# Overlapping the transposes of the segment sums with their addition on VectorE, and retuning when the expert units and the write-back of kept rows run near the end

A Trainium2 kernel in raw Bass, reviewed for correctness before it was run.

## The reference

~~~python
import numpy as np
import jax
import jax.numpy as jnp
def _softmax(x, axis=-1):
    return jax.nn.softmax(x, axis=axis)
def _gelu(x):
    return jax.nn.gelu(x, approximate=True)
def _silu(x):
    return jax.nn.silu(x)
def _sigmoid(x):
    return jax.nn.sigmoid(x)
def _layernorm(x, axis=-1, eps=1e-05):
    m = jnp.mean(x, axis=axis, keepdims=True)
    v = jnp.var(x, axis=axis, keepdims=True)
    return (x - m) / jnp.sqrt(v + eps)
def _scatter_add(tgt, idx, src, axis=0):
    return tgt.at[idx].add(src)
def _segment_sum(src, seg, n):
    return jax.ops.segment_sum(src, seg, n)
kernel_name = 'mk_gps_d1_gnn_r8_133619'
def setup_inputs(seed: int=0):
    np.random.seed(seed)
    _w = jnp.asarray
    def _rec_inputs():
        import jax
        import jax.numpy as jnp
        _gk = jax.random.key(seed)
        x = -0.0002117 + 1 * jax.random.normal(jax.random.fold_in(_gk, 1), (12500, 256), jnp.float32)
        _s = jax.random.randint(jax.random.fold_in(_gk, 2), (100000,), 0, 12500, jnp.int32)
        _d = jax.random.randint(jax.random.fold_in(_gk, 3), (100000,), 0, 12500, jnp.int32)
        _loop = jnp.arange(12500, dtype=jnp.int32)
        src = jnp.concatenate([_s, _d, _loop])
        dst = jnp.concatenate([_d, _s, _loop])
        _o = jnp.argsort(dst, stable=True)
        src = src[_o]
        dst = dst[_o]
        edge_weight = jax.random.uniform(jax.random.fold_in(_gk, 12), (212500,), jnp.float32, 0.0, 0.03125)
        return (x, src, dst, edge_weight)
    x, src, dst, edge_weight = _rec_inputs()
    def _L0_gnn_setup():
        import jax, jax.numpy as jnp
        import numpy as np
        N_NODES = 12500
        N_EDGES = 400000
        DIM = 256
        LEAKY_SLOPE = 0.2
        EPS = 1e-12
        key = jax.random.key(seed)
        ks = jax.random.split(key, 8)
        embeddings = jax.random.normal(ks[0], (N_NODES, DIM), dtype=jnp.float32)
        edge_src = jax.random.randint(ks[1], (N_EDGES,), 0, N_NODES, dtype=jnp.int32)
        edge_dst = jax.random.randint(ks[2], (N_EDGES,), 0, N_NODES, dtype=jnp.int32)
        edge_val = jax.random.uniform(ks[3], (N_EDGES,), dtype=jnp.float32) / 32.0
        scale = 1.0 / np.sqrt(DIM)
        W1 = jax.random.normal(ks[4], (DIM, DIM), dtype=jnp.float32) * scale
        b1 = jax.random.normal(ks[5], (DIM,), dtype=jnp.float32) * 0.01
        W2 = jax.random.normal(ks[6], (DIM, DIM), dtype=jnp.float32) * scale
        b2 = jax.random.normal(ks[7], (DIM,), dtype=jnp.float32) * 0.01
        return {'embeddings': embeddings, 'edge_src': edge_src, 'edge_dst': edge_dst, 'edge_val': edge_val, 'W1': W1, 'b1': b1, 'W2': W2, 'b2': b2}
    _L0_gnn_all = _L0_gnn_setup()
    _L0_gnn_in = {k: v for k, v in _L0_gnn_all.items() if k in ('W1', 'b1', 'W2', 'b2')}
    del _L0_gnn_all
    def _L0_mix_setup():
        import jax, jax.numpy as jnp
        import numpy as np
        MIDC = 256
        HEADS = 8
        HEADC = MIDC // HEADS
        EPS = 1e-05
        def _ln(x, gamma, beta):
            mu = jnp.mean(x, axis=-1, keepdims=True)
            var = jnp.var(x, axis=-1, keepdims=True)
            return (x - mu) * jax.lax.rsqrt(var + EPS) * gamma + beta
        key = jax.random.key(seed)
        ks = jax.random.split(key, 8)
        B, HW, C = (8, 512, MIDC)
        s = 1.0 / np.sqrt(C)
        return {'x': jax.random.normal(ks[0], (B, HW, C), jnp.float32), 'w_qkv': jax.random.normal(ks[1], (C, 3 * C), jnp.float32) * s, 'b_qkv': jnp.zeros((3 * C,), jnp.float32), 'kln_g': jnp.ones((HEADC,), jnp.float32), 'kln_b': jnp.zeros((HEADC,), jnp.float32), 'vln_g': jnp.ones((HEADC,), jnp.float32), 'vln_b': jnp.zeros((HEADC,), jnp.float32), 'w1': jax.random.normal(ks[2], (C, C), jnp.float32) * s, 'b1': jnp.zeros((C,), jnp.float32), 'w2': jax.random.normal(ks[3], (C, C), jnp.float32) * s, 'b2': jnp.zeros((C,), jnp.float32)}
    _L0_mix_all = _L0_mix_setup()
    _L0_mix_in = {k: v for k, v in _L0_mix_all.items() if k in ('w_qkv', 'b_qkv', 'kln_g', 'kln_b', 'vln_g', 'vln_b', 'w1', 'b1', 'w2', 'b2')}
    del _L0_mix_all
    def _L0_ffn_setup():
        import math
        import jax, jax.numpy as jnp
        import numpy as np
        CAPACITY_FACTOR = 1.25
        key = jax.random.key(seed)
        ks = jax.random.split(key, 5)
        B, L, D, F, E = (8, 1024, 256, 1024, 8)
        h = jax.random.normal(ks[0], (B, L, D), dtype=jnp.float32)
        gate_w = jax.random.normal(ks[1], (D, E), dtype=jnp.float32) * 0.02
        gate_b = jnp.zeros((E,), dtype=jnp.float32)
        w1 = jax.random.normal(ks[2], (E, D, F), dtype=jnp.float32) * (1.0 / math.sqrt(D))
        b1 = jnp.zeros((E, F), dtype=jnp.float32)
        w2 = jax.random.normal(ks[3], (E, F, D), dtype=jnp.float32) * (1.0 / math.sqrt(F))
        b2 = jnp.zeros((E, D), dtype=jnp.float32)
        return {'h': h, 'gate_w': gate_w, 'gate_b': gate_b, 'w1': w1, 'b1': b1, 'w2': w2, 'b2': b2}
    _L0_ffn_all = _L0_ffn_setup()
    _L0_ffn_in = {k: v for k, v in _L0_ffn_all.items() if k in ('gate_w', 'gate_b', 'w1', 'b1', 'w2', 'b2')}
    del _L0_ffn_all
    return {'x': x, 'src': src, 'dst': dst, 'edge_weight': edge_weight, 'L0_gnn_W1': _L0_gnn_in['W1'], 'L0_gnn_b1': _L0_gnn_in['b1'], 'L0_gnn_W2': _L0_gnn_in['W2'], 'L0_gnn_b2': _L0_gnn_in['b2'], 'L0_mix_w_qkv': _L0_mix_in['w_qkv'], 'L0_mix_b_qkv': _L0_mix_in['b_qkv'], 'L0_mix_kln_g': _L0_mix_in['kln_g'], 'L0_mix_kln_b': _L0_mix_in['kln_b'], 'L0_mix_vln_g': _L0_mix_in['vln_g'], 'L0_mix_vln_b': _L0_mix_in['vln_b'], 'L0_mix_w1': _L0_mix_in['w1'], 'L0_mix_b1': _L0_mix_in['b1'], 'L0_mix_w2': _L0_mix_in['w2'], 'L0_mix_b2': _L0_mix_in['b2'], 'L0_ffn_gate_w': _L0_ffn_in['gate_w'], 'L0_ffn_gate_b': _L0_ffn_in['gate_b'], 'L0_ffn_w1': _L0_ffn_in['w1'], 'L0_ffn_b1': _L0_ffn_in['b1'], 'L0_ffn_w2': _L0_ffn_in['w2'], 'L0_ffn_b2': _L0_ffn_in['b2']}
def reference(x, src, dst, edge_weight, L0_gnn_W1, L0_gnn_b1, L0_gnn_W2, L0_gnn_b2, L0_mix_w_qkv, L0_mix_b_qkv, L0_mix_kln_g, L0_mix_kln_b, L0_mix_vln_g, L0_mix_vln_b, L0_mix_w1, L0_mix_b1, L0_mix_w2, L0_mix_b2, L0_ffn_gate_w, L0_ffn_gate_b, L0_ffn_w1, L0_ffn_b1, L0_ffn_w2, L0_ffn_b2):
    import jax
    import jax.numpy as jnp
    def _L0_gnn_ref(embeddings, edge_src, edge_dst, edge_val, W1, b1, W2, b2):
        import jax, jax.numpy as jnp
        import numpy as np
        N_NODES = 12500
        N_EDGES = 400000
        DIM = 256
        LEAKY_SLOPE = 0.2
        EPS = 1e-12
        ego_emb = embeddings @ W1.T + b1
        messages = edge_val[:, None] * embeddings[edge_src]
        neighbor_emb = jax.ops.segment_sum(messages, edge_dst, num_segments=embeddings.shape[0])
        interaction_emb = neighbor_emb * embeddings
        side_emb = (neighbor_emb + interaction_emb) @ W2.T + b2
        out = ego_emb + side_emb
        out = jnp.where(out >= 0, out, LEAKY_SLOPE * out)
        norm = jnp.sqrt(jnp.sum(out * out, axis=1, keepdims=True))
        return out / jnp.maximum(norm, EPS)
    def _L0_mix_ref(x, w_qkv, b_qkv, kln_g, kln_b, vln_g, vln_b, w1, b1, w2, b2):
        import jax, jax.numpy as jnp
        import numpy as np
        MIDC = 256
        HEADS = 8
        HEADC = MIDC // HEADS
        EPS = 1e-05
        def _ln(x, gamma, beta):
            mu = jnp.mean(x, axis=-1, keepdims=True)
            var = jnp.var(x, axis=-1, keepdims=True)
            return (x - mu) * jax.lax.rsqrt(var + EPS) * gamma + beta
        B, HW, C = x.shape
        bias = x
        qkv = (x @ w_qkv + b_qkv).reshape(B, HW, HEADS, 3 * HEADC)
        qkv = qkv.transpose(0, 2, 1, 3)
        q, k, v = jnp.split(qkv, 3, axis=-1)
        k = _ln(k, kln_g, kln_b)
        v = _ln(v, vln_g, vln_b)
        kv = jnp.einsum('bhnd,bhne->bhde', k, v) / HW
        out = jnp.einsum('bhnd,bhde->bhne', q, kv)
        out = out.transpose(0, 2, 1, 3).reshape(B, HW, C)
        ret = out + bias
        h = jax.nn.gelu(ret @ w1 + b1, approximate=False)
        return h @ w2 + b2 + bias
    def _L0_ffn_ref(h, gate_w, gate_b, w1, b1, w2, b2):
        import math
        import jax, jax.numpy as jnp
        import numpy as np
        CAPACITY_FACTOR = 1.25
        B, L, D = h.shape
        E = gate_w.shape[1]
        T = B * L
        C = max(1, math.ceil(CAPACITY_FACTOR * T / E))
        x = h.reshape(T, D)
        logits = x @ gate_w + gate_b
        probs = jax.nn.softmax(logits, axis=-1)
        idx = jnp.argmax(probs, axis=-1)
        prb = jnp.take_along_axis(probs, idx[:, None], axis=1)[:, 0]
        one_hot = jax.nn.one_hot(idx, E, dtype=jnp.float32)
        pos = (jnp.cumsum(one_hot, axis=0) * one_hot).sum(-1).astype(jnp.int32) - 1
        kept = pos < C
        pos_safe = jnp.where(kept, pos, C)
        buf = jnp.zeros((E, C, D), dtype=h.dtype).at[idx, pos_safe].set(x, mode='drop')
        hmid = jax.nn.relu(jnp.einsum('ecd,edf->ecf', buf, w1) + b1[:, None, :])
        ybuf = jnp.einsum('ecf,efd->ecd', hmid, w2) + b2[:, None, :]
        pos_g = jnp.minimum(pos, C - 1)
        y_tok = ybuf[idx, pos_g] * (prb * kept)[:, None]
        y = y_tok.reshape(B, L, D)
        y = jnp.nan_to_num(y, nan=0.0, posinf=10000.0, neginf=-10000.0)
        return y
    xn = _layernorm(x, axis=-1)
    x = x + _L0_gnn_ref(xn, src, dst, edge_weight, L0_gnn_W1, L0_gnn_b1, L0_gnn_W2, L0_gnn_b2) + _L0_mix_ref(xn[None], L0_mix_w_qkv, L0_mix_b_qkv, L0_mix_kln_g, L0_mix_kln_b, L0_mix_vln_g, L0_mix_vln_b, L0_mix_w1, L0_mix_b1, L0_mix_w2, L0_mix_b2)[0]
    x = x + _L0_ffn_ref(_layernorm(x, axis=-1)[None], L0_ffn_gate_w, L0_ffn_gate_b, L0_ffn_w1, L0_ffn_b1, L0_ffn_w2, L0_ffn_b2)[0]
    return x
_drawn_inputs = setup_inputs
def setup_inputs(seed=0):
    import zlib
    import numpy as np
    out = dict(_drawn_inputs(seed))
    spreads = {'L0_mix_b_qkv': (0.0, 0.1),
     'L0_mix_kln_g': (1.0, 0.6),
     'L0_mix_kln_b': (0.0, 0.39),
     'L0_mix_vln_g': (1.0, 0.547),
     'L0_mix_vln_b': (0.0, 0.36),
     'L0_mix_b1': (0.0, 0.1),
     'L0_mix_b2': (0.0, 0.1),
     'L0_ffn_gate_b': (0.0, 0.1),
     'L0_ffn_b1': (0.0, 0.8),
     'L0_ffn_b2': (0.0, 0.8)}
    factors = {'edge_weight': 8.0, 'L0_gnn_b1': 8.0, 'L0_gnn_W2': 8.0, 'L0_gnn_b2': 8.0}
    for name, (base, spread) in spreads.items():
        noise = np.random.default_rng([zlib.crc32(name.encode()), seed]).standard_normal(out[name].shape)
        drawn = base * np.exp(spread * noise) if base else spread * noise
        out[name] = jnp.asarray(drawn.astype(out[name].dtype))
    for name, factor in factors.items():
        out[name] = (out[name] * factor).astype(out[name].dtype)
    return out
~~~

## The kernel before

This version passed the check below.

Parts that the change does not touch are left out, as marked.

~~~python
import math
from contextlib import ExitStack
import concourse.bass as bass
from concourse import mybir
F32 = mybir.dt.float32
F32R = mybir.dt.float32r
I32 = mybir.dt.int32
ALU = mybir.AluOpType
ACT = mybir.ActivationFunctionType
AX = mybir.AxisListType
P = 128
GROUP = 2
SIDE = 4
PC = SIDE * GROUP
LOAD = PC // 2
WIN = 24
COLS = 32
SPAN = (SIDE - 1) * COLS + WIN
MARGIN = 96
STEP = 32
WIDE = 500
EPS = 1e-5
NORM_EPS = 1e-12
LEAKY = 0.2
HEADC = 32
CAPACITY_FACTOR = 1.25
LAP_TILES = 32
UNIT_TILES = 2
def build(nc, x, src, dst, weight, dst_grouped, gnn_w1t, gnn_b1, gnn_w2t, gnn_b2,
          wqt_bq, wkv, bkv, v_gamma, v_beta, k_scale, mix_w1, mix_b1, mix_w2, mix_b2,
          gate_w, gate_b, ffn_first, ffn_w2, ffn_b2, out, edges):
    N, D = x.shape
    H = D // P
    T = -(-N // P)
    CHUNKS = src.shape[1]
    GROUPS = CHUNKS // GROUP
    PAIRS = GROUPS // SIDE
    FILLED = -(-edges // P)
    FILLED_GROUPS = -(-FILLED // GROUP)
    NE = gate_w.shape[1]
    FF = ffn_w2.shape[2] // D * P
    FC = FF // P
    CAP = max(1, math.ceil(CAPACITY_FACTOR * N / NE))
    SLOT_TILES = -(-CAP // P)
    TABLE = NE * SLOT_TILES
    WIDE_WINDOWS = -(-N // WIDE)
    LAP = LAP_TILES * P
    LAPS = -(-T // LAP_TILES)
    LAP_W = LAP + WIN
    UNIT = UNIT_TILES * P
    SLOTS = (N + NE * (P - 1)) // P
    SINGLE_BATCHES = 8
    FLUSH = 2
    RT = 4
    RB = 7
    ACC_W = max(WIDE_WINDOWS * WIDE, T * P, N + WIN) + 100
    TOKENS = 8
    HEADS = D // HEADC
    GP, GJ = dst_grouped.shape[0], dst_grouped.shape[1] // (GROUP * P)
    assert GP * GJ == GROUPS == SIDE * PAIRS and TABLE <= P and D == 2 * P
    assert TABLE == P and SLOTS < P and SLOT_TILES % UNIT_TILES == 0 and SLOT_TILES & SLOT_TILES - 1 == 0
    assert GJ * GROUP * P <= LAP and UNIT_TILES * H * P <= 512 and FC % (2 * UNIT_TILES) == 0
    def rows(t):
        return min(P, N - t * P)
    ctx = ExitStack()
    before_e = ExitStack()
    with ctx:
        def sb(name, shape, dt=F32):
            return ctx.enter_context(nc.sbuf_tensor(name, shape, dt))
        def sem(name):
            return ctx.enter_context(nc.semaphore(name))
        def sems(name, n):
            return [sem(f"{name}{i}") for i in range(n)]
        xn_d = nc.dram_tensor("xn_scratch", [N, D], F32).ap()
        xnt_d = nc.dram_tensor("xnt_scratch", [H, P, T * P], F32).ap()
        h2_d = nc.dram_tensor("h2_scratch", [N, 2 * D], F32).ap()
        ZERO_AT = (T - LAP_TILES) * P
        far_d = nc.dram_tensor("far_scratch", [P, H, ZERO_AT + P], F32).ap()
        BACK_ROWS, BACK_SLOTS = 8, 2
        kept_d = nc.dram_tensor("kept_scratch", [-(-SLOTS // BACK_ROWS), P, BACK_ROWS * D], F32).ap()
        acc = before_e.enter_context(nc.sbuf_tensor("acc", [P, H, ACC_W], F32, side="right"))
# ... lines 82 to 87 left out
        STEPS = -(-GROUPS // STEP)
# ... lines 89 to 95 left out
        ROW_SLOTS = 6 * LOAD
        rows_sb = sb("rows_sb", [P, ROW_SLOTS, D])
        S_SLOTS = 3
        s_sb = sb("s_sb", [P, S_SLOTS, PC, WIN])
        SUM_SLOTS = 2
        sums = sb("sums", [SPAN, SUM_SLOTS, D])
        BA = 7
        stat6 = sb("stat6", [P, 2 * BA, 6])
# ... lines 104 to 130 left out
        CS = 2
# ... lines 132 to 135 left out
        ARENA = 10256
        arena = before_e.enter_context(nc.sbuf_tensor("arena", [P, ARENA], F32, side="right"))
        psum = [ctx.enter_context(nc.psum_tensor(f"bank{i}", [P, 512], F32)) for i in range(8)]
# ... lines 139 to 150 left out
        A_SLOTS = 4
# ... lines 152 to 170 left out
        starts = arena[:, taken[0]:taken[0] + STEPS * STEP].bitcast(I32)
        assert taken[0] >= A_SLOTS * BA * D and taken[0] + STEPS * STEP <= ARENA
        pt_sb = carve(H, D + 1)
        kv_bd = carve(H, P)
        taken[0] = 0
        XS, RS, OS = 4, 3, 4
# ... lines 177 to 195 left out
        WIDE_SLOTS = 2
# ... lines 197 to 209 left out
        EARLY_PAIRS = 8
        EARLY = EARLY_PAIRS * PC
        RAW_PAIRS = 12
        RAW = RAW_PAIRS * PC
        ROW_PAIRS = ROW_SLOTS // PC
        AGAIN_PAIRS = 6
        assert ROW_SLOTS % PC == 0 and EARLY_PAIRS % ROW_PAIRS == ROW_PAIRS - 1 and (ROW_PAIRS - 1) * PC * D >= CHUNKS + GROUPS
        assert RAW_PAIRS == EARLY_PAIRS + ROW_PAIRS + 1 and PC == 4 * H and AGAIN_PAIRS < EARLY_PAIRS
        late_weights = [w[:, h, :] for w in (weff, w2m_sb, w1g_sb, w2g_sb) for h in range(H)]
        early_rows = [behind(h, EARLY // H, D) for h in range(H)]
# ... lines 220 to 241 left out
        YS = 3
# ... lines 243 to 258 left out
        MOST_SLOTS = 22
# ... lines 260 to 284 left out
        s_built, pair_mm, pair_copied = sem("s_built"), sem("pair_mm"), sem("pair_copied")
        pair_turned, grp_added = sem("pair_turned"), sem("grp_added")
        kv_ticked, kv_copied, kv_squared = sem("kv_ticked"), sem("kv_copied"), sem("kv_squared")
        kv_summed, kv_rooted, kv_scaled = sem("kv_summed"), sem("kv_rooted"), sem("kv_scaled")
# ... lines 289 to 318 left out
        NB = len(batches)
        ZERO_PIECES = 8
        ACT_TILES = 6
        early_at = [2, 5, 7, 9] + [NB + e for e in range(RAW_PAIRS - 4)]
        EARLY_DONE = sum(v < NB for v in early_at)
        assert all(a < b for a, b in zip(early_at, early_at[1:])) and early_at[EARLY_DONE - 1] + 1 < NB
        def batch_dmas(tiles, dram, view):
            full = [t for t in tiles if rows(t) == P]
# ... lines 327 to 357 left out
        KV_TICKS, KV_PAIRS, C_STEPS = T + 5, 43 + RAW_PAIRS, 9
        FIRST_KV = RAW_PAIRS + H + 1
# ... lines 360 to 371 left out
        FIRST_C = KV_PAIRS + 3
        side[FIRST_C].append(("tables", 0))
        enters = []
        for t in range(T):
            ready = min((groups_before(t) - 1) // SIDE, PAIRS - 2)
            enters.append(max([FIRST_C + t, ready] + [e + 1 for e in enters[-1:]]))
        dense = [t for t in range(RB, T, RB) if enters[t] == FIRST_C + t]
        ends = dense + list(range(T - RB, dense[-1] + RT - 1, -RT))[::-1] + [T]
        routes = [range(a, b) for a, b in zip([0] + ends, ends) if a < b]
        assert T > 3 and all(len(v) <= RB for v in routes)
        chosen_at = [enters[v[-1]] + C_STEPS - 1 for v in routes]
        rank_at = [p + (1 if p >= PAIRS else 2) for p in chosen_at]
        build_at, slots_at = [], []
        for b, tiles in enumerate(routes):
            for i, t in enumerate(tiles):
                build_at.append(max([rank_at[b] + (i // RT if b < len(routes) - 1 else 0)] + build_at[-1:]))
            slots_at.append(build_at[-1] + rank_at[b] - chosen_at[b])
            assert not b or rank_at[b] > slots_at[b - 1]
        SINGLE_FROM = len(routes) - SINGLE_BATCHES
        def tiles_after(b):
# ... lines 392 to 403 left out
        K = len(units)
        batch_of = [b for b, _, _ in units]
        def size(k):
            return units[k][2]
# ... lines 408 to 425 left out
        LAST = len(routes) - 1
        FINAL = [k for k in range(K) if batch_of[k] == LAST]
        SKIPS = FINAL[4:]
        assert len(FINAL) % 2 == 0 and LAST in queued
        def small_steps(p, at_end):
            found = []
            for b in range(len(routes)):
                if (chosen_at[b] >= PAIRS) == at_end:
                    if rank_at[b] == p:
                        found.append(("rank", b))
                    if slots_at[b] == p and b in queued:
                        found.append(("slots", b))
            return found if at_end else early_steps(p) + found
        def early_steps(p):
            found = [("logit", t) for t, e in enumerate(enters) if e + 8 == p]
            for b in range(len(routes)):
                if chosen_at[b] + 1 == p:
                    found.append(("sums", b))
            tiles = [t for t in range(T) if build_at[t] + 1 == p]
            if tiles:
                found.append(("table", tiles))
            return found
        def groups_to(p):
            return sum(1 for i in range(FIRST_C, p + 1) for at_end in (False, True)
                       if (i < p or not at_end) and small_steps(i, at_end))
        last_c = slots_at[-1]
        for p in range(FIRST_C, last_c + 1):
            at_place(p).append(("early", p))
            at_place(p).append(("late", p))
        PE_PLACE, PE_EXPERT, PE_TURN = 10.0, 3.3, 0.9
        PE_STEP = {1: 1.2, 3: 3.0, 7: 0.5, 8: 0.7}
        e_ticks = [(k, j) for k in range(K + 1) for j in range(1, ticks(k) + 1)]
        first_tick = [n for n, (k, j) in enumerate(e_ticks) if j == 1]
        last_tick = [first_tick[k] + ticks(k) - 1 for k in range(K)]
        sums_at = [p + 1 for p in chosen_at]
        def most_ticks(p):
            return 2 if p < PAIRS - 3 or p == sums_at[-1] else PAIRS < p < sums_at[-1]
        e_place, time, p = [], 0.0, FIRST_C
        wanted_at = [slots_at[b] + (4 if slots_at[b] + 4 < PAIRS else 2) for b in batch_of]
        for k, j in e_ticks:
            cost = PE_EXPERT + PE_TURN * (j == 1)
            if j == 1 and k < K:
                wanted = wanted_at[k]
            while True:
                if p > last_c:
                    if e_place and e_place[-1] == p:
                        p += 1
                        continue
                    if j == 1 and k < K and p < wanted:
                        p += 1
                        continue
                    break
                if (j > 1 or k == K or p >= wanted) and time >= cost and e_place.count(p) < most_ticks(p):
                    time -= cost
                    break
                p += 1
                time = min(time, PE_PLACE / 2)
                time += PE_PLACE - (1.9 if p < PAIRS else 0.0)
                time -= sum(v for s_, v in PE_STEP.items() if p - s_ in enters)
            e_place.append(p)
        for n, (k, j) in enumerate(e_ticks):
            here = at_place(e_place[n])
            after = next((i for i, v in enumerate(here) if v == ("late", e_place[n])), len(here))
            if e_place[n] == sums_at[-1] and ("unit", n - 1) not in here:
                here.insert(0, ("unit", n))
            elif e_place[n] >= PAIRS or ("unit", n - 1) in here or after == len(here):
                here.append(("unit", n))
            else:
                here.insert(after, ("unit", n))
        for p in range(PAIRS, last_c + 1):
            side[p].append(("end", p))
        PLACES = len(side)
        def place_of(k, j):
            return e_place[first_tick[k] + j - 1]
        turn_first, turn_ahead = {}, {}
        for k in range(K):
            if k and e_place[last_tick[k - 1]] >= wanted_at[k]:
                turn_ahead[last_tick[k - 1]] = k
            else:
                turn_first[first_tick[k]] = k
        turn_place = {k: e_place[n] for v in (turn_first, turn_ahead) for n, k in v.items()}
        def done_place(k):
            return e_place[last_tick[k] + FLUSH]
        w1_at, w2_at, gather_at, scatter_at = ([[] for _ in range(PLACES)] for _ in range(4))
        for k in range(K):
            known = slots_at[batch_of[k]] + 1
            w1_at[max([known] + [place_of(k - 1, 1)] * (k > 1))].append(k)
            w2_at[max([known] + [place_of(k - 1, 2)] * (k > 1))].append(k)
            lag = wanted_at[k] - slots_at[batch_of[k]] - 1
            ahead = 1 if turn_place[k] < PAIRS + 2 else 3
            asked = max(known - 1 + lag, turn_place[k] - ahead)
            if wanted_at[k] >= PAIRS:
                asked = max(asked, PAIRS)
            assert asked <= turn_place[k]
            gather_at[asked].append(k)
            scatter_at[min(done_place(k) + 1, PLACES - 1)].append(k)
        kept = [k for p in range(PAIRS - 1) for k in scatter_at[p]]
        assert kept == list(range(len(kept)))
        kept_tiles = sum(size(k) for k in kept)
        keep_at = [[k for k in v if k < len(kept)] for v in scatter_at]
        scatter_at = [[k for k in v if k >= len(kept)] for v in scatter_at]
        backs = [range(a, min(a + BACK_ROWS, kept_tiles)) for a in range(0, kept_tiles, BACK_ROWS)]
        keepers = [[k for k in kept if set(columns_of(k)) & set(v)] for v in backs]
        quiet = [p for p in range(PAIRS + 1, last_c + 1) for _ in range(4)]
        tail = [place_of(k, 1) for k in range(K) if place_of(k, 1) > last_c + 4][:-1]
        each = -(-(kept_tiles - len(quiet)) // len(tail))
        quiet += [p for p in tail for _ in range(each)]
        back_at = [[] for _ in range(PLACES)]
        for col, p in zip(range(kept_tiles), quiet):
            back_at[p].append(col)
        assert kept_tiles <= len(quiet)
        back_place = {col: p for p in range(PLACES) for col in back_at[p]}
        back_ld_at = [[] for _ in range(PLACES)]
        for i in range(len(backs)):
            back_ld_at[PAIRS if i < BACK_SLOTS else back_place[backs[i - BACK_SLOTS][-1]] + 1].append(i)
        def y_value(k):
            return 16 * sum(size(i) for i in range(k % YS, k + 1, YS) if i >= len(kept))
        def kept_value(k):
            return 16 * (k // YS + 1)
        def new_value(k):
            return 16 * ((k - SKIPS[0]) // 2 + 1)
        def w2_value(k):
            return 16 * (k // 2 + 1) + 32 * (k % 2 == 0)
        def kv_steps(k, order):
            return [(k - s, s) for s in order if 0 <= k - s < T]
        def kv_turned(t):
            return t + 1
        def kv_product(t):
            return t + 2
        def kv_outer(t):
            return t + 5
        KV_BANKS = 3
        def kv_bank(t):
            return psum[(2, 3, 1)[t % KV_BANKS]]
        def c_steps(p, order):
            return [(enters.index(p - s), s) for s in order if p - s in enters]
# ... lines 562 to 572 left out
        def table_row(t):
            s = table_slot(t)
            return at_row[:, s, :] if s < RT else late_rows[:, s - RT, 0:2 * P]
        late_unit = next(k for k in range(K + 1) if k == K or turn_place[k] > last_c + 1)
        bank_uses = []
        for n, (k, j) in enumerate(e_ticks):
# ... lines 579 to 593 left out
        COUNT_AT = NE + RB * NE
        RANK_AT, SLOT_AT = COUNT_AT + NE, COUNT_AT + NE + 2
# ... lines 596 to 603 left out
        def sync_program(sp):
# ... lines 605 to 662 left out
            def expert_of(k):
                col = columns_of(k)[0]
                sp.wait_ge(q_ready, queue_value(batch_of[k]))
                return sp.value_load(expert_i[:, col:col + 1], min_val=0, max_val=NE - 1)
            def load_first(k):
# ... lines 668 to 695 left out
            for p in range(PLACES):
# ... lines 697 to 725 left out
                for k in w1_at[p]:
                    if k not in SKIPS:
                        load_first(k)
                for k in w2_at[p]:
                    if k not in SKIPS:
                        load_second(k)
                for k in keep_at[p]:
# ... lines 733 to 735 left out
        def gpsimd_program(pool):
# ... lines 737 to 805 left out
            def gather_rows(q):
                p = q // 2
                if p < RAW_PAIRS:
                    return
                if same_home_before(p) is not None:
                    pool.wait_ge(pair_mm, same_home_before(p) + 1)
                for c in filled(range(q * LOAD, (q + 1) * LOAD)):
# ... lines 813 to 816 left out
            def gather_unit(k):
                b = batch_of[k]
                tokens = min((routes[b][-1] + 1) * P, N)
                if k == 0 or batch_of[k - 1] != b:
                    pool.wait_ge(q_ready, queue_value(b))
                    for t in range(max(0, routes[b][-1] + 1 - OS), routes[b][-1] + 1):
# ... lines 823 to 835 left out
            def scatter_unit(k):
                tokens = min((routes[batch_of[k]][-1] + 1) * P, N)
                if k - YS >= len(kept):
                    pool.wait_ge(y_st[k % YS], y_value(k - YS))
# ... lines 840 to 845 left out
            def scatter_back(col):
                b = col // BACK_ROWS
                s, k = b % BACK_SLOTS, next(k for k in kept if col in columns_of(k))
                tokens = min((routes[batch_of[k]][-1] + 1) * P, N)
                pool.wait_ge(back_ld[s], 16 * (b // BACK_SLOTS + 1))
                pool.indirect_dma_start(
# ... lines 852 to 889 left out
                pool.wait_ge(back_st[s], 16 * sum(len(v) for v in backs[s::BACK_SLOTS]))
        def tensor_program(pe):
            pe.wait_ge(consts, 8)
            pe.wait_ge(gmin_made, 3)
            for i in range(2):
                m = pe.matmul(psum[1 + i][:, 0:GROUPS // 2], ones[0:GP, :],
                              spread_min[0:GP, i * GROUPS // 2:(i + 1) * GROUPS // 2], start=True, stop=True)
            m.then_inc(gmin_all, 1)
            pe.wait_ge(flag_cols, 1)
            pe.matmul(psum[0][0:1, 0:P], flag_f[:, :], ident[:, :], start=True, stop=True).then_inc(flag_row, 1)
            def multiply_pair(p):
                pe.wait_ge(s_built, p + 1)
                if p < RAW_PAIRS:
                    pe.wait_ge(early_normed, PC * (p + 1))
                elif home(p)[0] == "behind acc":
                    pe.wait_ge(early_ld[p - RAW_PAIRS], 2 * 16 * PC)
                else:
                    for q in (2 * p, 2 * p + 1):
                        pe.wait_ge(row_ld[q % len(row_ld)], row_value(q))
                if p >= 1:
                    pe.wait_ge(pair_copied, p)
                for j in range(GROUP):
                    for i in range(SIDE):
                        c = (SIDE * p + i) * GROUP + j
                        if c >= FILLED:
                            continue
                        m = pe.matmul(psum[0][i * COLS:i * COLS + WIN, 0:D], s_sb[:, p % S_SLOTS, i * GROUP + j, :],
                                      chunk_row(c), start=j == 0, stop=j == GROUP - 1 or c + 1 >= FILLED,
                                      tile_position=(0, i * COLS))
                m.then_inc(pair_mm, 1)
            def turn_pair(p):
                pe.wait_ge(pair_copied, p + 1)
                if p:
                    pe.wait_ge(grp_added, SIDE * p)
                for h in range(H):
                    m = pe.transpose(psum[7][:, h * P:h * P + SPAN], sums[:, p % SUM_SLOTS, h * P:(h + 1) * P],
                                     ident[0:SPAN, 0:SPAN])
                m.then_inc(pair_turned, 1)
            def kv_step(t, s):
                r, par = rows(t), t % 2
                if s == 1:
                    pe.wait_ge(xn_ld[t % R1], 16 * (t // R1 + 1))
                    if t >= 1:
                        pe.wait_ge(kv_copied, t)
                    for h in range(H):
                        m = pe.transpose(psum[4][:, h * P:h * P + r], xb[0:r, t % R1, h * P:(h + 1) * P], ident[0:r, 0:r])
                elif s == 2:
                    kv = kv_bank(t)
                    pe.wait_ge(centred, 1)
                    pe.wait_ge(kv_copied, t + 1)
                    if t >= KV_BANKS:
                        pe.wait_ge(kv_scaled, t - KV_BANKS + 1)
                    pe.matmul(kv[0:r, :], ones_r[:, 0:r].bitcast(F32R), bkv_hl[:, :].bitcast(F32R), start=True, stop=False)
                    for h in range(H):
                        m = pe.matmul(kv[0:r, :], xnt[:, t % R1, h, 0:r], wkv_sb[:, h, :], start=False, stop=h == H - 1)
                elif s == 5:
                    pe.wait_ge(kv_scaled, t + 1)
                    for h in range(H):
                        pe.matmul(psum[5 + h][:, 0:P + 1], kvn[0:r, par, h, 0:P], kvn[0:r, par, H + h, :],
                                  start=t == 0, stop=False)
                        m = pe.matmul(psum[5 + h][:, D:D + P], ones[0:r, :], kvn[0:r, par, H + h, 0:P],
                                      start=False, stop=t == T - 1)
                return m
            def fold_step(i):
                if i == 1:
                    pe.wait_ge(fold_kv, 1)
                    pe.wait_ge(wld2, 16 * 11)
                    for h in range(H):
# ... lines 958 to 1011 left out
            def small_products(p, at_end):
                steps = small_steps(p, at_end)
                if not steps:
                    return
                small = psum[6]
# ... lines 1017 to 1019 left out
                for kind, k in steps:
                    if kind == "logit":
                        r = rows(k)
                        pe.wait_ge(c_copied, k + 1)
                        for h in range(H):
                            m = pe.matmul(small[0:r, 0:NE], h2t[:, k % 2, h, 0:r], gate_sb[:, h, :],
                                          start=h == 0, stop=h == H - 1)
                    elif kind == "sums":
                        n = len(routes[k]) * NE
                        pe.wait_ge(r_hot, k + 1)
# ... lines 1030 to 1067 left out
            def unit_tick(n):
# ... lines 1069 to 1073 left out
                if k < K:
# ... lines 1075 to 1088 left out
                    m.then_inc(l1_mm, 1)
                if n and e_ticks[n - 1][0] < K:
                    second_layer(*e_ticks[n - 1])
            def second_layer(k, j):
                bank = psum[y_bank(k)]
                pe.wait_ge(l1_relu, relu_value(k, j))
                if j == 1:
# ... lines 1096 to 1099 left out
                    pe.wait_ge(hot_spread, k + 1)
                    if y_bank_before(k) is not None:
                        pe.wait_ge(y_scaled, columns_of(y_bank_before(k))[-1] + 1)
                    for i, col in enumerate(columns_of(k)):
                        pe.matmul(bank[:, i * D:(i + 1) * D], hot_wide.bitcast(F32R), b2_parts.bitcast(F32R),
                                  start=i == 0, stop=False)
                for f in range(per_tick(k) * (j - 1), per_tick(k) * j):
                    tiles = range(size(k))
                    for i in tiles if f < FC - 1 else reversed(tiles):
                        m = pe.matmul(bank[:, i * D:(i + 1) * D], hid[:, f, i * P:(i + 1) * P], w2_sb[k % 2][:, f, :],
                                      start=False, stop=f == FC - 1 and i == 0)
                m.then_inc(l2_mm, 1)
            def side_step(kind, k):
                if kind == "kv":
                    m = None
                    for t, s in kv_steps(k, (5, 2, 1)):
                        m = kv_step(t, s)
                    if m is not None:
                        m.then_inc(kv_ticked, 1)
                elif kind == "fold":
# ... lines 1120 to 1124 left out
                elif kind == "late":
                    for t, s in c_steps(k, (1, 3)):
                        c_step(t, s)
                elif kind == "unit":
                    unit_tick(k)
                elif kind == "end":
# ... lines 1131 to 1154 left out
        def vector_program(dve):
# ... lines 1156 to 1173 left out
            EDGE_STEPS, EDGE_FROM = 6, 4
# ... lines 1175 to 1311 left out
                            win = acc[:, h, u * WIDE:(u + 1) * WIDE]
                            far_link(dve.tensor_tensor(win, win, psum[h][:, 0:WIDE], ALU.add))
                    dve.sem_clear(far_sum)
                    dve.sem_clear(far_dve)
                    dve.sem_inc(far_done, 1)
                dve.sem_inc(far_added, 1)
                dve.wait_ge(far_kept, 16)
                dve.memset(acc[:, :, LAP:LAP_W], 0.0).then_inc(far_dve, 1)
                dve.wait_ge(far_dve, 1)
                dve.wait_ge(again_ld, 16 * (RAW - 2 * PC))
            dve.sem_inc(far_passed, 1)
            def build_s(p):
                if p >= S_SLOTS:
                    dve.wait_ge(pair_mm, p - S_SLOTS + 1)
                c0, c = PC * p, PC
                s = s_sb[:, p % S_SLOTS, :, :]
                wide = [P, c, WIN]
                link(dve.tensor_tensor(s, rel_sb[:, c0:c0 + c].unsqueeze(2).broadcast_to(wide),
                                       iota_win[:, :].unsqueeze(1).broadcast_to(wide), ALU.is_equal))
                dve.tensor_tensor(s, s, wgt_sb[:, c0:c0 + c].unsqueeze(2).broadcast_to(wide), ALU.mult
                                  ).then_inc(s_built, 1)
            loaded = [LAP_TILES - 1]
            def add_groups(p):
                while loaded[0] < last_tile(SIDE * p + SIDE - 1):
                    loaded[0] += 1
                    k = loaded[0] - LAP_TILES
                    assert enters[k] + 4 < min(p + 2, PAIRS), (p, k)
                    dve.wait_ge(acc_ld[k % len(acc_ld)], 16 * (k // len(acc_ld) + 1))
                _, starts_at = nc.values_load_multi_w_load_instructions(
                    gmin_sb[0:1, SIDE * p:min(SIDE * p + SIDE, FILLED_GROUPS)], engines=[mybir.EngineType.DVE], min_val=0, max_val=LAP - 1,
                    skip_runtime_bounds_check_because="VectorE bounds every start below the length of a lap")
                dve.wait_ge(pair_turned, p + 1)
                turned = psum[7][:, 0:H * P].rearrange("p (h w) -> p h w", h=H)
                for i, at in enumerate(starts_at):
                    if p or i:
                        dve.wait_ge(grp_added, SIDE * p + i)
                    win = acc[:, :, bass.ds(at, WIN)]
                    dve.tensor_tensor(win, win, turned[:, :, i * COLS:i * COLS + WIN], ALU.add).then_inc(grp_added, 1)
            def kv_step(t, s):
                r, par = rows(t), t % 2
                if s == 3:
                    dve.wait_ge(kv_squared, t + 1)
                    dve.tensor_reduce(ss[0:r, par, :], by_head(sq[0:r, par, :]), AX.X, ALU.add).then_inc(kv_summed, 1)
                elif s == 4:
                    kv = kv_bank(t)
                    dve.wait_ge(kv_rooted, t + 1)
                    link(dve.reciprocal(ss[0:r, par, :], ss[0:r, par, :]))
                    if t >= 2:
                        dve.wait_ge(kv_ticked, kv_outer(t - 2))
                    heads = [r, 2 * H, P // HEADC, HEADC]
                    dve.tensor_tensor(kvn[0:r, par, :, 0:P].rearrange("p a (b c) -> p a b c", c=HEADC),
                                      kv[0:r, :].rearrange("p (a b c) -> p a b c", a=2 * H, c=HEADC),
                                      ss[0:r, par, :].rearrange("p (a b) -> p a b", a=2 * H).unsqueeze(3).broadcast_to(heads),
                                      ALU.mult).then_inc(kv_scaled, 1)
            def fold_step(i):
                if i == 0:
                    link(dve.memset(kv_bd, 0.0))
                    dve.wait_ge(kv_ticked, kv_outer(T - 1))
                    last = (H - 1, P // HEADC - 1)
                    for h in range(H):
                        gam, bet = gam_v[:, h * P:(h + 1) * P], bet_v[:, h * P:(h + 1) * P]
                        scaled, moved = spread[:, 0, h, :], spread[:, 1, h, :]
                        link(dve.tensor_copy(sum_k[:, h:h + 1], psum[5 + h][:, P:P + 1]))
                        link(dve.tensor_tensor(scaled, psum[5 + h][:, 0:P], gam, ALU.mult))
                        link(dve.scalar_tensor_tensor(scaled, bet, sum_k[:, h:h + 1], scaled, ALU.mult, ALU.add))
# ... lines 1377 to 1401 left out
            def c_step(t, s):
                r, par = rows(t), t % 2
                hid_t, gnn, base = c_out[0:r, t % OS, :, :], c_gnn[0:r, par, :], c_base[0:r, par, :]
                if s == 2:
                    dve.wait_ge(c_ld[t % XS], 16 * (t // XS + 1))
                    dve.wait_ge(grp_added, groups_before(t))
                    if t >= 2:
                        dve.wait_ge(c_mm, t - 1)
                    col = lap_column(t)
                    if t and col == 0:
                        link(dve.tensor_tensor(acc[:, :, 0:WIN], acc[:, :, 0:WIN], acc[:, :, LAP:LAP_W], ALU.add))
                        link(dve.memset(acc[:, :, LAP:LAP_W], 0.0))
# ... lines 1414 to 1496 left out
            def fill_slots(b):
                u0, u1 = tiles_after(b - 1), tiles_after(b)
                n, here = u1 - u0, slice(u0, u1)
                token, chance, expert = (psum[6][:, SLOT_AT + i * n:SLOT_AT + (i + 1) * n] for i in range(3))
                idf, empty = sel[:, 0:n], sel[:, MOST_SLOTS:MOST_SLOTS + n]
                link(dve.tensor_copy(expert_i[:, here], expert[0:1, :]))
                link(dve.tensor_scalar(expert_hot[:, here], expert[0:2 * NE, :], expert_no[0:2 * NE, :], None,
                                       ALU.is_equal))
                link(dve.tensor_scalar(gat_i[:, here], token, 1.0, 0.0, ALU.subtract, ALU.max))
                link(dve.tensor_copy(sprb[:, here], chance))
                link(dve.tensor_single_scalar(idf, token, 1.0, ALU.subtract))
                link(dve.tensor_single_scalar(empty, idf, 0.0, ALU.is_lt))
                link(dve.scalar_tensor_tensor(empty, empty, float(2 * N), idf, ALU.mult, ALU.add))
                link(dve.tensor_copy(sca_i[:, here], empty))
                dve.sem_inc(q_ready, 1)
                if b == LAST:
# ... lines 1513 to 1519 left out
            def read_small(p, at_end):
                steps = small_steps(p, at_end)
                if not steps:
                    return
                small_groups[0] += 1
                for kind, k in steps:
                    if kind == "sums":
                        weigh(k)
                dve.wait_ge(small_mm, small_groups[0])
                for kind, k in steps:
                    if kind == "logit":
# ... lines 1531 to 1533 left out
                        link(dve.tensor_tensor(lgs[0:r, k - first_of(k), :], psum[6][0:r, 0:NE], gateb_sb[0:r, :], ALU.add))
                    elif kind == "sums":
                        place_tokens(k)
                        find_full(k)
# ... lines 1538 to 1548 left out
            def side_step(kind, k):
# ... lines 1550 to 1554 left out
                elif kind == "laps":
                    assert usual_start(SIDE * (RAW_PAIRS + 5)) + MARGIN < LAP
                    count_by_lap()
                elif kind == "fold":
# ... lines 1559 to 1567 left out
                elif kind == "late":
# ... lines 1569 to 1573 left out
                    for t in range(T):
                        if build_at[t] == k:
                            build_table(t)
                elif kind == "unit":
                    unit_tick(k)
                    if e_place[k] < PAIRS:
                        finish_unit(k)
            def unit_tick(n):
                k, j = e_ticks[n]
                if k < K and j == 1:
                    col = columns_of(k)[0]
                    if k:
# ... lines 1586 to 1658 left out
            def build_table(t):
                if table_before(t) is not None:
                    dve.wait_ge(small_mm, table_group(table_before(t)))
                if table_slot(t) >= RT:
# ... lines 1663 to 1669 left out
            for p in range(PLACES):
# ... lines 1671 to 1684 left out
                for kind, k in side[p]:
                    if kind == "unit" and p >= PAIRS:
                        finish_unit(k)
        def scalar_program(act):
# ... lines 1689 to 1738 left out
            def copy_pair(p):
                act.wait_ge(pair_mm, p + 1)
                if p >= SUM_SLOTS:
                    act.wait_ge(pair_turned, p - SUM_SLOTS + 1)
                act.copy(sums[:, p % SUM_SLOTS, :], psum[0][0:SPAN, 0:D]).then_inc(pair_copied, 1)
            def kv_step(t, s):
                r, par = rows(t), t % 2
# ... lines 1746 to 1827 left out
            def side_step(kind, k):
# ... lines 1829 to 1831 left out
                elif kind == "early":
                    for t, s in c_steps(k, (7,)):
                        c_step(t, s)
                    for b in range(len(routes)):
                        if chosen_at[b] + 1 == k and chosen_at[b] < PAIRS:
                            exponents(b)
                elif kind == "late":
                    for t, s in c_steps(k, (4, 1)):
                        c_step(t, s)
                    for b in range(len(routes)):
                        if chosen_at[b] == k and chosen_at[b] >= PAIRS:
                            exponents(b)
                elif kind == "unit":
                    unit_tick(k)
            for p in range(PLACES):
# ... lines 1847 to 1862 left out
def kernel(**inputs):
# ... lines 1864 to 1869 left out
    edges = given["src"].shape[0]
    unit = GROUP * P
    groups = -(-edges // (SIDE * unit)) * SIDE
    def padded(a, fill):
        whole = np.full(groups * unit, fill, a.dtype)
        whole[:edges] = a
        return whole
# ... lines 1877 to 1883 left out
    def tiled(of, name):
        return np.tile(given[f"L0_mix_{of}ln_{name}"], heads)
# ... lines 1886 to 1890 left out
    arrays = {
        "x": given["x"],
        "src": columns(padded(given["src"], 0)), "dst": columns(dst),
        "weight": columns(padded(given["edge_weight"], 0)),
        "dst_grouped": dst.reshape(groups // per_row, per_row * unit),
        "gnn_w1t": given["L0_gnn_W1"].T, "gnn_b1": given["L0_gnn_b1"],
        "gnn_w2t": given["L0_gnn_W2"].T, "gnn_b2": given["L0_gnn_b2"],
# ... lines 1898 to 1911 left out
    for name, a in arrays.items():
        a = np.ascontiguousarray(a)
        feeds[f"{name}_in"] = a
        args.append(nc.dram_tensor(f"{name}_in", a.shape, my.dt.from_np(a.dtype), kind="ExternalInput").ap())
    args.append(nc.dram_tensor("out_dram", (n, d), my.dt.float32, kind="ExternalOutput").ap())
# ... lines 1917 to 1920 left out
~~~

## The change

The transposed pair sums take turns in the two halves of PSUM bank 7, selected by `p % 2`. TensorE can then transpose pair p while VectorE is still adding pair p-1 into `acc`, and it waits only until pair p-2 has been added. The end of the schedule is retuned too: units of batches whose slots come after the pairs start one place later, the special position of a unit at the last `sums` place goes away, and two rather than four kept tiles are written back per quiet place. The aim is fewer stalls on TensorE and a smoother tail.

~~~diff
--- before.py
+++ after.py
@@ -460,9 +460,9 @@
         sums_at = [p + 1 for p in chosen_at]
         def most_ticks(p):
             return 2 if p < PAIRS - 3 or p == sums_at[-1] else PAIRS < p < sums_at[-1]
         e_place, time, p = [], 0.0, FIRST_C
-        wanted_at = [slots_at[b] + (4 if slots_at[b] + 4 < PAIRS else 2) for b in batch_of]
+        wanted_at = [slots_at[b] + (4 if slots_at[b] + 4 < PAIRS else 2 if slots_at[b] < PAIRS else 3) for b in batch_of]
         for k, j in e_ticks:
             cost = PE_EXPERT + PE_TURN * (j == 1)
             if j == 1 and k < K:
                 wanted = wanted_at[k]
@@ -485,11 +485,9 @@
             e_place.append(p)
         for n, (k, j) in enumerate(e_ticks):
             here = at_place(e_place[n])
             after = next((i for i, v in enumerate(here) if v == ("late", e_place[n])), len(here))
-            if e_place[n] == sums_at[-1] and ("unit", n - 1) not in here:
-                here.insert(0, ("unit", n))
-            elif e_place[n] >= PAIRS or ("unit", n - 1) in here or after == len(here):
+            if e_place[n] >= PAIRS or ("unit", n - 1) in here or after == len(here):
                 here.append(("unit", n))
             else:
                 here.insert(after, ("unit", n))
         for p in range(PAIRS, last_c + 1):
@@ -525,9 +523,9 @@
         keep_at = [[k for k in v if k < len(kept)] for v in scatter_at]
         scatter_at = [[k for k in v if k >= len(kept)] for v in scatter_at]
         backs = [range(a, min(a + BACK_ROWS, kept_tiles)) for a in range(0, kept_tiles, BACK_ROWS)]
         keepers = [[k for k in kept if set(columns_of(k)) & set(v)] for v in backs]
-        quiet = [p for p in range(PAIRS + 1, last_c + 1) for _ in range(4)]
+        quiet = [p for p in range(PAIRS + 1, last_c + 1) for _ in range(2)]
         tail = [place_of(k, 1) for k in range(K) if place_of(k, 1) > last_c + 4][:-1]
         each = -(-(kept_tiles - len(quiet)) // len(tail))
         quiet += [p for p in tail for _ in range(each)]
         back_at = [[] for _ in range(PLACES)]
@@ -918,12 +916,12 @@
                                       tile_position=(0, i * COLS))
                 m.then_inc(pair_mm, 1)
             def turn_pair(p):
                 pe.wait_ge(pair_copied, p + 1)
-                if p:
-                    pe.wait_ge(grp_added, SIDE * p)
+                if p >= 2:
+                    pe.wait_ge(grp_added, SIDE * (p - 1))
                 for h in range(H):
-                    m = pe.transpose(psum[7][:, h * P:h * P + SPAN], sums[:, p % SUM_SLOTS, h * P:(h + 1) * P],
+                    m = pe.transpose(psum[7][:, (p % 2 * H + h) * P:(p % 2 * H + h) * P + SPAN], sums[:, p % SUM_SLOTS, h * P:(h + 1) * P],
                                      ident[0:SPAN, 0:SPAN])
                 m.then_inc(pair_turned, 1)
             def kv_step(t, s):
                 r, par = rows(t), t % 2
@@ -1340,9 +1338,9 @@
                 _, starts_at = nc.values_load_multi_w_load_instructions(
                     gmin_sb[0:1, SIDE * p:min(SIDE * p + SIDE, FILLED_GROUPS)], engines=[mybir.EngineType.DVE], min_val=0, max_val=LAP - 1,
                     skip_runtime_bounds_check_because="VectorE bounds every start below the length of a lap")
                 dve.wait_ge(pair_turned, p + 1)
-                turned = psum[7][:, 0:H * P].rearrange("p (h w) -> p h w", h=H)
+                turned = psum[7][:, p % 2 * H * P:(p % 2 + 1) * H * P].rearrange("p (h w) -> p h w", h=H)
                 for i, at in enumerate(starts_at):
                     if p or i:
                         dve.wait_ge(grp_added, SIDE * p + i)
                     win = acc[:, :, bass.ds(at, WIN)]
~~~

## The check

The check is the build for the chip, then a run in the instruction-level simulator with its race detector on. The run must end, and the outputs must be finite and agree with the reference within bounds. The ways it can end:

A. it passes
B. a data race: two accesses to the same memory (SBUF, PSUM or DRAM) that nothing orders, a PSUM bank conflict among them
C. a semaphore race: a wait that different increments can meet, or an increment or clear that is not ordered with a wait and can change what the wait sees
D. deadlock or hang: instructions wait on each other for ever, whether the build finds the cycle, the simulator stops, or the run times out
E. NaN or inf turns up in an output or on the way
F. wrong values: finite, but they differ from the reference by more than the check allows
G. a read of memory that was never written or still holds another tile's data, or an access out of bounds
H. the build refuses the kernel: no space, an operand or instruction that the hardware rules do not allow, or a check of the builder such as low-precision accumulation
I. the chip stops the program with an error

## The review, before the run

**Bank 7: the riskiest place.** TensorE writes it in `turn_pair`; VectorE reads it in `add_groups`.

Before the change, `pe.wait_ge(grp_added, SIDE * p)` held transpose p until all four additions of pair p-1 were complete. The two engines therefore never held the bank together. Now the wait is `grp_added >= SIDE * (p - 1)`, and for p = 1 there is none.

By bytes the halves are disjoint. With H = 2, even pairs write columns 0–119 and 128–247; odd pairs write 256–375 and 384–503. The largest column is 503 < 512. The reader's slice `p % 2 * H * P` matches. Half p%2 was last read by pair p-2, whose count is 4(p-1), exactly the new wait. Reuse of bytes is covered.

By bank they are not disjoint. All 512 fp32 columns of `psum[7]` are one 2 KiB bank. Both the transposes and the additions span all 128 partitions, so all four quadrants coincide. The Trainium skill's PSUM page says that a TensorE write and a VectorE read of one bank and quadrant collide even at different columns. The hardware does not arbitrate; it raises an error and can return wrong data.

**Does something else order the two?** Take p = 5.
- PE needs `pair_copied >= 6` and `grp_added >= 16`, which means pairs 0–3 are added.
- VectorE adds pair 4 after `pair_turned >= 5`, and moves `grp_added` from 16 to 20.
- `pair_copied` 6 needs `pair_mm` 6, which needs `s_built` 6. `build_s(5)` waits only for `pair_mm >= 3`, and copy 5 needs `pair_turned >= 4`. None of these waits names the additions of pair 4.
- Only VectorE's program order could help, if `build_s(5)` followed `add_groups(4)`. That loop is left out. The assert with `min(p + 2, PAIRS)` suggests that additions trail by about two places, and three `s_sb` slots let building run ahead. If that order existed, the old wait would have been redundant.

So transpose 5 writes bank 7 while VectorE reads pair 4 from it. Overlap on nearly every trip is the purpose of the edit. Other code shown keeps banks exclusive: `psum[0]` and `psum[4]` use 256 columns yet wait for the whole copy, and `kv_bank` rotates real banks.

**Checked and found safe**
- Semaphore counts: each pair adds one to `pair_turned` and four to `grp_added`. The last pair has three filled groups (831 in all), and no later transpose waits on it. All waits are `>=` on rising counts.
- `sums` slots: `copy_pair(p)` still waits `pair_turned >= p - 1`, so two slots suffice.
- Deadlock in the pair loop: the new wait is weaker than the old one, so it closes no cycle.
- Written bits: a transpose clears the bank's bits but not its data. Nothing accumulates in bank 7 in `turn_pair`, so the other half keeps its values.
- Uninitialised reads: the reader takes columns up to 3·32+24 = 120 per head, all written.
- Registers and numerics: `starts_at`, the operands and the fp32 arithmetic are unchanged.

**Schedule changes**
- `wanted_at` becomes slots+3 past `PAIRS`, so `lag` is 2. The gather is asked for no earlier than slots+2, before the turn at slots+3 or later; `assert asked <= turn_place[k]` guards it.
- The unit at `sums_at[-1]` is now appended after the place's late step and before `end`. It stays in tick order for every engine that walks `side`.
- Fewer `quiet` entries make `each` larger, so `assert kept_tiles <= len(quiet)` holds while `tail` is non-empty. Back loads still follow `back_place`.
- The remaining doubt is bank choice among late units in lines left out, which is derived from the same tables.

The place that deserves the least trust is the pair of `turn_pair` and `add_groups` sharing bank 7.

Chances: A 0.19, B 0.68, C 0.02, D 0.04, E 0.01, F 0.02, G 0.01, H 0.02, I 0.01.

Forecast: B

## The result

The version failed with a data race.

~~~text
PsumBankConflict: PSUM bank conflict (core 0): DVE READ(bank7) and the earlier PE WRITE(bank7) both use PSUM bank 7, partitions 0-31, and nothing orders them: the earlier instruction is PE instruction #31 and engine DVE is only synchronized with PE instructions through #29. Two engines may not access one 2048-byte PSUM bank within the same 32-partition quadrant at the same time, reads included and whether or not their bytes overlap (here partitions 0-127 on PE and 0-127 on DVE): the bank is one single-ported RAM per partition and the hardware does not arbitrate. On trn2 the NEFF runs to completion and NRT reports TRAINIUM_NC_ERROR_TYPE_PSUM_COLLISION (NRT_EXEC_COMPLETED_WITH_ERR, code 1004), a colliding read can return corrupted data and a colliding Activation or DVE write is mostly dropped; measured for every pairing of a PE write, an Activation read or write and a DVE read or write in one block, clean across quadrants and across banks. Order the two with a semaphore wait, or put them on different banks. (neuron-cc's scheduler fences such pairs, in a pass concourse does not run; Tile serializes the accesses to each PSUM bank.)
Prior Instruction I-11005 :  PE Matmult out=[dt.float32@bank7_set+384:[[512, 128], [1, 120]]] in=[dt.float32@ident_set:[[128, 120], [1, 120]], dt.float32@sums_set+384:[[512, 120], [1, 128]]] start_tensor_calc=True stop_tensor_calc=True is_transpose=True tile_size=(128, 128) tile_position=(0, 0)  update:S[pair_turned]++1
Current Instruction I-22979 : DVE TensorTensor out=[dt.float32@acc_set:R[DVE_tmp_22982][[25288, 128], [12644, 2], [1, 24]]] in=[dt.float32@acc_set:R[DVE_tmp_22982][[25288, 128], [12644, 2], [1, 24]], dt.float32@bank7_set:[[512, 128], [128, 2], [1, 24]]] op=AluOpType.add  update:S[grp_added]++1
~~~

## The repair

A later version passed the same check. Against the failing version:

~~~diff
--- before.py
+++ after.py
@@ -505,19 +505,19 @@
         def done_place(k):
             return e_place[last_tick[k] + FLUSH]
         w1_at, w2_at, gather_at, scatter_at = ([[] for _ in range(PLACES)] for _ in range(4))
         for k in range(K):
             known = slots_at[batch_of[k]] + 1
             w1_at[max([known] + [place_of(k - 1, 1)] * (k > 1))].append(k)
             w2_at[max([known] + [place_of(k - 1, 2)] * (k > 1))].append(k)
             lag = wanted_at[k] - slots_at[batch_of[k]] - 1
             ahead = 1 if turn_place[k] < PAIRS + 2 else 3
-            asked = max(known - 1 + lag, turn_place[k] - ahead)
+            asked = max(known - 1 + lag if slots_at[batch_of[k]] < PAIRS else known, turn_place[k] - ahead)
             if wanted_at[k] >= PAIRS:
                 asked = max(asked, PAIRS)
             assert asked <= turn_place[k]
             gather_at[asked].append(k)
             scatter_at[min(done_place(k) + 1, PLACES - 1)].append(k)
         kept = [k for p in range(PAIRS - 1) for k in scatter_at[p]]
         assert kept == list(range(len(kept)))
         kept_tiles = sum(size(k) for k in kept)
         keep_at = [[k for k in v if k < len(kept)] for v in scatter_at]
@@ -911,22 +911,22 @@
                         c = (SIDE * p + i) * GROUP + j
                         if c >= FILLED:
                             continue
                         m = pe.matmul(psum[0][i * COLS:i * COLS + WIN, 0:D], s_sb[:, p % S_SLOTS, i * GROUP + j, :],
                                       chunk_row(c), start=j == 0, stop=j == GROUP - 1 or c + 1 >= FILLED,
                                       tile_position=(0, i * COLS))
                 m.then_inc(pair_mm, 1)
             def turn_pair(p):
                 pe.wait_ge(pair_copied, p + 1)
-                if p >= 2:
-                    pe.wait_ge(grp_added, SIDE * (p - 1))
+                if p:
+                    pe.wait_ge(grp_added, SIDE * p)
                 for h in range(H):
-                    m = pe.transpose(psum[7][:, (p % 2 * H + h) * P:(p % 2 * H + h) * P + SPAN], sums[:, p % SUM_SLOTS, h * P:(h + 1) * P],
+                    m = pe.transpose(psum[7][:, h * P:h * P + SPAN], sums[:, p % SUM_SLOTS, h * P:(h + 1) * P],
                                      ident[0:SPAN, 0:SPAN])
                 m.then_inc(pair_turned, 1)
             def kv_step(t, s):
                 r, par = rows(t), t % 2
                 if s == 1:
                     pe.wait_ge(xn_ld[t % R1], 16 * (t // R1 + 1))
                     if t >= 1:
                         pe.wait_ge(kv_copied, t)
                     for h in range(H):
@@ -1333,19 +1333,19 @@
                 while loaded[0] < last_tile(SIDE * p + SIDE - 1):
                     loaded[0] += 1
                     k = loaded[0] - LAP_TILES
                     assert enters[k] + 4 < min(p + 2, PAIRS), (p, k)
                     dve.wait_ge(acc_ld[k % len(acc_ld)], 16 * (k // len(acc_ld) + 1))
                 _, starts_at = nc.values_load_multi_w_load_instructions(
                     gmin_sb[0:1, SIDE * p:min(SIDE * p + SIDE, FILLED_GROUPS)], engines=[mybir.EngineType.DVE], min_val=0, max_val=LAP - 1,
                     skip_runtime_bounds_check_because="VectorE bounds every start below the length of a lap")
                 dve.wait_ge(pair_turned, p + 1)
-                turned = psum[7][:, p % 2 * H * P:(p % 2 + 1) * H * P].rearrange("p (h w) -> p h w", h=H)
+                turned = psum[7][:, 0:H * P].rearrange("p (h w) -> p h w", h=H)
                 for i, at in enumerate(starts_at):
                     if p or i:
                         dve.wait_ge(grp_added, SIDE * p + i)
                     win = acc[:, :, bass.ds(at, WIN)]
                     dve.tensor_tensor(win, win, turned[:, :, i * COLS:i * COLS + WIN], ALU.add).then_inc(grp_added, 1)
             def kv_step(t, s):
                 r, par = rows(t), t % 2
                 if s == 3:
                     dve.wait_ge(kv_squared, t + 1)
~~~

## Which parts matter

Each of these was run through the same check:

- only the part of the repair at lines 514 to 514 (from `asked = max(known - 1 + lag, turn_place[k] - ahead)`) of the failing version: failed with a data race, as before
- only the part of the repair at lines 920 to 923 (from `if p >= 2:`) of the failing version: read memory that it had not written, or went out of bounds ("RuntimeError: Attempt to read data for psum tensor bank7 (id: 8) accessed memory that's uninitialized")
- only the part of the repair at lines 1342 to 1342 (from `turned = psum[7][:, p % 2 * H * P:(p % 2 + 1) * H * P].rearrange("p (h`) of the failing version: failed with a data race, as before
- the repair without its part at lines 514 to 514 (from `asked = max(known - 1 + lag, turn_place[k] - ahead)`) of the failing version: passed the check
- the repair without its part at lines 920 to 923 (from `if p >= 2:`) of the failing version: failed with a data race, as before
- the repair without its part at lines 1342 to 1342 (from `turned = psum[7][:, p % 2 * H * P:(p % 2 + 1) * H * P].rearrange("p (h`) of the failing version: read memory that it had not written, or went out of bounds ("RuntimeError: Attempt to read data for psum tensor bank7 (id: 8) accessed memory that's uninitialized")

## Why

**The fault.** Two changed places share `psum[7]`, a single 2 KiB bank. `turn_pair` now writes at `(p % 2 * H + h) * P`, and `add_groups` reads at `p % 2 * H * P`. The halves do not overlap in bytes, but both sit in bank 7 and both accesses span partitions 0–127. At the same time the transpose's wait was relaxed from `grp_added >= SIDE * p` to `pe.wait_ge(grp_added, SIDE * (p - 1))`, with no wait on `grp_added` at all for p = 1.

**How the message arises.** The PE write lands at `bank7_set+384` and carries the `pair_turned` increment. Column 384 is (1·2 + 1)·128, so it is the second head of an odd pair. The DVE read starts at column 0 of the bank, so it is the first window (i = 0) of an even pair.

Call the even pair p. Before its additions VectorE waits for `pair_turned >= p + 1`, which covers every transpose up to pair p and nothing later. An earlier odd pair would therefore be ordered, so the odd pair is a later one.

It is p+1. Before the first addition of pair p, `grp_added` stands at 4p. That lets `turn_pair(p + 1)` through under the new wait, while pair p+3 would need 4(p+2). So the transpose of p+1 and the additions of p may run together. The tool reports this as DVE being synchronized with PE only through #29, while the write is #31.

Under the old wait, `turn_pair(p + 1)` needed `grp_added >= 4(p + 1)`, which means every addition of pair p. The bank then changed hands strictly: PE, VectorE, PE.

**What the repair does.** The part at 920–923 restores the strict wait and puts both heads back in columns 0–247. Without that part the race returns, so it is the part that removes the race. Alone it fails differently, with an uninitialised read of bank7: VectorE still looks in the upper half for odd pairs, and PE no longer writes there.

The part at 1342 puts the reader back on the lower half. Alone it leaves the race. Leaving it out gives the same uninitialised read. The two parts are needed together, the first for order and the second to match the address.

This is a cure and not a silencing, because the semaphores again order every transpose of `turn_pair` against every read of the bank in `add_groups`. It also gives up the overlap that the two halves were meant to allow.

**What has nothing to do with it.** The part at 514, the new `asked` expression, does not matter: alone it still races, and the repair without it passes. The changed `wanted_at`, the removed placement at `sums_at[-1]` and the `quiet` count of two all stay in the repaired version, which passes.

**Not settled.** The numbers of the two pairs do not follow from the message alone. The part at 920–923 holds the wait and the column together, and they were not run apart. Restoring only `if p: pe.wait_ge(grp_added, SIDE * p)` and keeping both halves should also order the bank; not run. A second real bank for odd pairs, which would keep the overlap, was not run, and whether one is free is not shown.

## On a chip

It can do harm on trn2 when the two accesses overlap in time. The Trainium skill's PSUM page says that a TensorE write against a VectorE read in one bank and quadrant raises a collision even at disjoint columns, ends with status 1004 and can give the reader wrong data. How often the overlap would occur in this kernel was not run on a chip.

## The review in hindsight

The review was right, and the deciding step was to ask about banks after the bytes had come out clean: "By bytes the halves are disjoint", then "By bank they are not disjoint. All 512 fp32 columns of `psum[7]` are one 2 KiB bank."

It then looked for another order between the two engines, followed `pair_copied`, `pair_mm` and `s_built` back for p = 5, and found no wait that names the additions of pair 4. The one remaining candidate was VectorE's program order in the omitted loop. The review met it with an inference: had that order existed, the old wait would have been redundant. That is not proof, since a kernel may hold a redundant wait, but the tool's message confirms that no such order existed.

Its worked case has an odd transpose against even additions, which is the parity in the tool's message. Its view that the schedule changes are harmless also holds, since those lines remain in the version that passed.

## What to carry to other kernels

When a PSUM buffer is split into two halves to let engines overlap, check whether the halves lie in different banks or different 32-partition quadrants; disjoint columns of one bank still conflict. When a wait on a PSUM tile is relaxed by one trip, count which trips of the reader and the writer may now run together, and ask what orders them by bank. Change or revert the writer's and the reader's columns together, since changing one alone makes the reader look at columns that the writer did not fill for that trip; two of the runs here read PSUM that was never written.
